# A change to a kernel

A Trainium2 kernel in raw Bass. Each change is traced through the code before it is run; then its result is given, and at the end why.

## The inputs

From the reference program:

~~~python
kernel_name = 'mk_seq_preln_d1_jaxref_r8_2ebc8a'
_drawn_inputs = setup_inputs
def setup_inputs(seed: int=0):
    np.random.seed(seed)
    _w = jnp.asarray
    def _L0_attn_setup():
        import jax, jax.numpy as jnp
        import numpy as np
        HIDDEN = 256
        N_HEADS = 16
        HEAD_DIM = HIDDEN // N_HEADS
        def rotate_half(x):
            x1, x2 = jnp.split(x, 2, axis=-1)
            return jnp.concatenate([-x2, x1], axis=-1)
        key = jax.random.key(seed)
        k0, k1, k2, k3, k4 = jax.random.split(key, 5)
        B, S = (1, 256)
        scale = 1.0 / np.sqrt(HIDDEN)
        return {'hidden_states': jax.random.normal(k0, (B, S, HIDDEN), dtype=jnp.float32), 'Wq': jax.random.normal(k1, (HIDDEN, HIDDEN), dtype=jnp.float32) * scale, 'Wk': jax.random.normal(k2, (HIDDEN, HIDDEN), dtype=jnp.float32) * scale, 'Wv': jax.random.normal(k3, (HIDDEN, HIDDEN), dtype=jnp.float32) * scale, 'Wo': jax.random.normal(k4, (HIDDEN, HIDDEN), dtype=jnp.float32) * scale, 'gate': jnp.zeros((1, N_HEADS, 1, 1), dtype=jnp.float32)}
    _L0_attn_in = _L0_attn_setup()
    def _L0_ffn_setup():
        import jax, jax.numpy as jnp
        import numpy as np
        B, S, D, H = (4, 256, 256, 1024)
        def fwht(x):
            orig_shape = x.shape
            n = orig_shape[-1]
            x = x.reshape(-1, n)
            h = 1
            while h < n:
                xb = x.reshape(-1, n // (2 * h), 2, h)
                a = xb[:, :, 0, :]
                b = xb[:, :, 1, :]
                x = jnp.stack([a + b, a - b], axis=2).reshape(-1, n)
                h *= 2
            scale = jnp.asarray(1.0 / np.sqrt(n), dtype=x.dtype)
            return (x * scale).reshape(orig_shape)
        key = jax.random.key(seed)
        kx, k1, k2, k3 = jax.random.split(key, 4)
        x = jax.random.normal(kx, (B, S, D), dtype=jnp.float32)
        W1 = jax.random.normal(k1, (H, D), dtype=jnp.float32) * (1.0 / np.sqrt(D))
        W2 = jax.random.normal(k2, (D, H), dtype=jnp.float32) * (1.0 / np.sqrt(H))
        W3 = jax.random.normal(k3, (H, D), dtype=jnp.float32) * (1.0 / np.sqrt(D))
        return {'x': x, 'W1': W1, 'W2': W2, 'W3': W3}
    _L0_ffn_in = _L0_ffn_setup()
    _d = {'L0_attn_hidden_states': _L0_attn_in['hidden_states'], 'L0_attn_Wq': _L0_attn_in['Wq'], 'L0_attn_Wk': _L0_attn_in['Wk'], 'L0_attn_Wv': _L0_attn_in['Wv'], 'L0_attn_Wo': _L0_attn_in['Wo'], 'L0_attn_gate': _L0_attn_in['gate'], 'L0_ffn_W1': _L0_ffn_in['W1'], 'L0_ffn_W2': _L0_ffn_in['W2'], 'L0_ffn_W3': _L0_ffn_in['W3']}
    _x0 = _d['L0_attn_hidden_states']
    _d['L0_attn_hidden_states'] = jax.random.normal(jax.random.fold_in(jax.random.key(seed), 1), (4, 256, 256), dtype=_x0.dtype)
    del _x0
    return _d
def setup_inputs(seed=0):
    import zlib
    import numpy as np
    out = dict(_drawn_inputs(seed))
    spreads = {'L0_attn_gate': (0.0, 2.0)}
    factors = {}
    for name, (base, spread) in spreads.items():
        noise = np.random.default_rng([zlib.crc32(name.encode()), seed]).standard_normal(out[name].shape)
        drawn = base * np.exp(spread * noise) if base else spread * noise
        out[name] = jnp.asarray(drawn.astype(out[name].dtype))
    for name, factor in factors.items():
        out[name] = (out[name] * factor).astype(out[name].dtype)
    return out
~~~

## The kernel

This version passes the check below. Parts that the changes do not touch are left out, as marked.

~~~python
from contextlib import ExitStack
import numpy as np
import concourse.bass as bass
from concourse import mybir
F32 = mybir.dt.float32
F32R = mybir.dt.float32r
ALU = mybir.AluOpType
ACT = mybir.ActivationFunctionType
AX = mybir.AxisListType
P = 128
NB, S, D = 4, 256, 256
NH, HD = 16, 16
FF = 1024
TT = S // P
DC = D // P
FC = FF // P
NG = NH // 4
HH = NH // DC
STRIP = 32
VW = HD + 1
ROW_STEP = 8
ROW_AT = (0, 4, 5)
MAXROW = 2
EPS = 1e-5
SCALE = HD ** -0.5
C_ID, C_HAD, C_NEG, C_COS, C_SIN, C_MASK = 0, P, 2 * P, 3 * P, 3 * P + S, 3 * P + 2 * S
NCONST = C_MASK + HH
def shape_constants():
# ... lines 29 to 37 left out
    c[:, C_ID:C_ID + P] = np.eye(P)
    c[:, C_HAD:C_HAD + P] = 1 - 2 * parity
    c[:, C_NEG:C_NEG + P] = 2 * parity - 1
    c[:, C_COS:C_COS + S] = np.cos(angle)
    c[:, C_SIN:C_SIN + S] = np.sin(angle)
    c[:, C_MASK:C_MASK + HH] = (i[:, None] % HH == np.arange(HH)[None, :])
    return c
def build(nc, x, wqT, wkT, wvT, woT, gate, w1T, w3T, w2T, const, out):
    with ExitStack() as ctx:
        def sb(name, shape, dt=F32):
            return ctx.enter_context(nc.sbuf_tensor(name, shape, dt))
        def sem(name):
            return ctx.enter_context(nc.semaphore(name))
        def bank(name):
            return ctx.enter_context(nc.psum_tensor(name, [P, 2, 256], F32))
        score_bank = [bank("score_bank0"), bank("score_bank1")]
        exp_bank = [bank("exp_bank0"), bank("exp_bank1")]
        pv_bank = bank("pv_bank")
        misc_bank = [bank("misc_bank0"), bank("misc_bank1")]
        qk_bank = misc_bank[::-1]
        down_bank = bank("down_bank")
        had_bank = exp_bank + [down_bank, pv_bank]
        v_bank = (down_bank,) + (misc_bank[0],) * (NB - 1)
        xs = sb("xs", [P, NB, TT, D])
        cst = sb("cst", [P, NCONST])
        ident = cst[:, C_ID:C_ID + P]
        had = cst[:, C_HAD:C_HAD + P], cst[:, C_NEG:C_NEG + P]
        cos2 = cst[:, C_COS:C_COS + S].unsqueeze(1).broadcast_to([P, 2, S])
        sin2 = cst[:, C_SIN:C_SIN + S].unsqueeze(1).broadcast_to([P, 2, S])
        mask = cst[:, C_MASK:C_MASK + HH].unsqueeze(2).broadcast_to([P, HH, VW])
        wide_raw = sb("wide_raw", [P, 2, DC, FF])
        narrow_raw = sb("narrow_raw", [P, 2048])
        wqkv_raw = narrow_raw[:, 0:3 * DC * D].rearrange("p (m c n) -> p m c n", m=3, c=DC)
        w2_b = wide_raw[:, 1, :, :].rearrange("p c (k n) -> p (c k) n", n=D)
        den_cols = narrow_raw[:, 0:NG * S]
        rden = narrow_raw[:, NG * S:]
        ffn_work = [wide_raw[:, 0, 0, 256 * k:256 * k + 256] for k in range(3)]
        wqkv_hi = sb("wqkv_hi", [P, 3, DC, D], F32R)
        wqkv_lo = sb("wqkv_lo", [P, 3, DC, D], F32R)
        w13_hi = sb("w13_hi", [P, 2, DC, FF], F32R)
        w13_lo = sb("w13_lo", [P, 2, DC, FF], F32R)
        w2_hi = sb("w2_hi", [P, FC, D], F32R)
        w2_lo = sb("w2_lo", [P, FC, D], F32R)
        wo = sb("wo", [P, NG, D])
        zeros = sb("zeros", [2, S])
# ... lines 83 to 96 left out
        part_lo = sb("part_lo", [P, DC, 2, S], F32R)
        feat = sb("feat", [P, DC, 2, S])
        q_stack = sb("q_stack", [P, NH, S], F32R)
        k_stack = sb("k_stack", [P, NH, S], F32R)
        v_strips = [sb("v_strips0", [P, TT, NH, STRIP]), sb("v_strips1", [P, TT, NH, STRIP])]
        kfT = sb("kfT", [P, TT, D])
        mem = sb("mem", [P, DC, HH, STRIP])
        rowmax_pad = sb("rowmax_pad", [P, P])
        rowmax = rowmax_pad[:, 0:NH * TT].rearrange("p (h t) -> p h t", t=TT)
        nmT_hi = sb("nmT_hi", [TT * NH, P], F32R)
        nmT_lo = sb("nmT_lo", [TT * NH, P], F32R)
        prob = sb("prob", [P, 8, TT, S])
        w2_in_raw = prob[:, 0:4, :, :].rearrange("p a t n -> p (a t) n")
        att = sb("att", [P, NG, S])
        w2_half = att, prod[:, 2:4, :, :].rearrange("p a m n -> p (a m) n")
        lin = wide_raw[:, 0, 1, :].rearrange("p (g n) -> p g n", g=NG)
        inv = sb("inv", [P, NG, S // STRIP])
        ginv = sb("ginv", [P, NG, S // STRIP])
        gcol = sb("gcol", [P, NG])
        gexp = sb("gexp", [P, NG])
        gsum = sb("gsum", [P, NG])
        gate2 = sb("gate2", [P, 2, NG])
        hid_hi = sb("hid_hi", [P, 3, S], F32R)
        hid_lo = sb("hid_lo", [P, 3, S], F32R)
        x_in = [sem(f"x_in{b}") for b in range(NB)]
        wqkv_in = [sem(f"w{m}_in") for m in "qkv"]
        w13_in = [sem("w1_in"), sem("w3_in")]
        (const_in, ident_in, w2_in, wo_in, gate_in, pad_zero, mhalf_set, wo_zero, stack_zero, zeros_set, v_const, mem_zero, wqkv_hi_s, wqkv_lo_s, w13_hi_s, w1_lo_s, w3_lo_s,
         had_ps, had_sb, fly, w2_hi_s, w2_lo_s, gate_exp, gate_s) = [sem(n) for n in (
             "const_in ident_in w2_in wo_in gate_in pad_zero mhalf_set wo_zero stack_zero zeros_set v_const mem_zero wqkv_hi_s wqkv_lo_s w13_hi_s w1_lo_s w3_lo_s "
             "had_ps had_sb fly w2_hi_s w2_lo_s gate_exp gate_s").split()]
        (ln_stats, ln_mv, ln_ve, ln_rstd, ln_xn, hT_ps, hT_hi_s, hT_lo_s, h2T_ps, h2T_hi_s, h2T_lo_s) = [
            sem(n) for n in ("ln_stats ln_mv ln_ve ln_rstd ln_xn hT_ps hT_hi_s hT_lo_s h2T_ps h2T_hi_s h2T_lo_s").split()]
        (qk_ps, v_ps, v_sb, rope_prod, rope_sum, part_hi_s, part_lo_s, neg_s, elu_s, feat_s, kfT_ps,
         kfT_sb, mem_ps, mem_sb, lin_ps, lin_sb) = [sem(n) for n in (
             "qk_ps v_ps v_sb rope_prod rope_sum part_hi_s part_lo_s neg_s elu_s feat_s kfT_ps "
             "kfT_sb mem_ps mem_sb lin_ps lin_sb").split()]
        stack_in = [sem("stack_in0"), sem("stack_in1")]
        (score_ps, rowmax_s, maxT_ps, nm_hi_s, nm_lo_s, maxrow_in, exp_ps, prob_s, pv_group, att_sb, dencol_s,
         inv_s, ginv_s, rden_s, norm_att, norm_lin, comb_s, wo_ps, x2_s) = [sem(n) for n in (
             "score_ps rowmax_s maxT_ps nm_hi_s nm_lo_s maxrow_in exp_ps prob_s pv_group att_sb dencol_s "
             "inv_s ginv_s rden_s norm_att norm_lin comb_s wo_ps x2_s").split()]
        (up_ps, tanh_s, gated_s, hid_s, hid_hi_s, hid_lo_s, down_ps, y_s, y_out) = [sem(n) for n in (
            "up_ps tanh_s gated_s hid_s hid_hi_s hid_lo_s down_ps y_s y_out").split()]
        block = ctx.enter_context(nc.Block())
        ROUNDS = range(-1, NB + 1)
        def hT_bank(b):
            return pv_bank if b == 1 else misc_bank[0]
        def head_bank(b, c):
            return exp_bank[c] if b == 1 else qk_bank[c]
        def chunk(b, c):
            return FC * b + c if 0 <= b < NB else None
        def chunk_bank(n):
            return (exp_bank if n % FC in (7, 0, 1, 2) else score_bank)[n % 2]
        def stack_count(b):
            return 16 * (6 + 7 * b)
        def has(b):
            return 0 <= b < NB
        PIECES = (slice(0, 2), slice(2, 3), slice(3, 4))
        NP = len(PIECES)
        LN_ORDER = []
# ... lines 158 to 163 left out
        LN = {key: n for n, key in enumerate(LN_ORDER)}
        def xn_read(n):
            which, b = LN_ORDER[n]
            return (hT_ps if which == 1 else h2T_ps), b + 1
        def butterfly(engine, s):
            engine.wait_ge(had_sb, 2 * s + 2)
            engine.wait_ge(w3_lo_s, 4)
            i, out_v = (v.rearrange("p (u i) n -> p u i n", i=2) for v in (w2_half[s], w2_b[:, 4 * s:4 * s + 4, :]))
            for k, op in enumerate((ALU.add, ALU.subtract)):
                engine.tensor_tensor(out_v[:, :, k], i[:, :, 0], i[:, :, 1], op).then_inc(fly, 1)
        @block.sync
        def _(sp):
            def xv(ap, b):
                return ap[b].rearrange("(t p) d -> p t d", p=P)
# ... lines 178 to 180 left out
            sp.dma_start(xs[:, 1], xv(x, 1)).then_inc(x_in[1], 16)
            sp.dma_start(w2_in_raw, w2T.rearrange("(c p) n -> p c n", p=P)).then_inc(w2_in, 16)
            for m, w in enumerate((w1T, w3T)):
                sp.dma_start(wide_raw[:, m], w.rearrange("(c p) n -> p c n", p=P)).then_inc(w13_in[m], 16)
            def late_loads():
                for b in range(2, NB):
                    sp.dma_start(xs[:, b], xv(x, b)).then_inc(x_in[b], 16)
                sp.wait_ge(wo_zero, 1)
                for j in range(4):
                    sp.dma_start(wo[STRIP * j:STRIP * j + HD, :, :],
                                 woT.rearrange("(g j e) n -> j e g n", j=4, e=HD)[j]).then_inc(wo_in, 16)
# ... lines 192 to 208 left out
            def load_max(b):
                sp.wait_ge(nm_lo_s, b + 1)
                sp.dma_start(q_stack[MAXROW + 1:MAXROW + 2, :, :].rearrange("o h (t n) -> o (h t) n", t=TT).bitcast(F32),
                             nmT_lo[:].bitcast(F32)).then_inc(maxrow_in, 16)
            def store(b):
                for tt in range(TT):
                    sp.wait_ge(y_s, TT * b + tt + 1)
                    sp.dma_start(out[b, tt * P:tt * P + P], xs[:, b, tt]).then_inc(y_out, 16)
# ... lines 217 to 229 left out
        def _(act):
            act.dma_start(gcol[:], gate).then_inc(gate_in, 16)
            act.dma_start(ident, const[:, 0:P]).then_inc(ident_in, 16)
            act.dma_start(wqkv_raw[:, 2], wvT.rearrange("(c p) n -> p c n", p=P)).then_inc(wqkv_in[2], 16)
            act.dma_start(cst[:, P:], const[:, P:]).then_inc(const_in, 16)
            act.wait_ge(gate_in, 16)
            act.activation(gexp[:], gcol[:], ACT.Exp, scale=-1.0).then_inc(gate_exp, 1)
            def split_wqkv(m):
                act.wait_ge(wqkv_in[m], 16)
                act.activation(wqkv_hi[:, m], wqkv_raw[:, m], ACT.Copy).then_inc(wqkv_hi_s, 1)
            def evac_hT(b):
                act.wait_ge(hT_ps, b + 1)
                if b >= 1:
                    act.wait_ge(v_ps, b)
                act.activation(hT_hi[:], hT_bank(b)[:], ACT.Copy).then_inc(hT_hi_s, 1)
            def split_parts(b, c):
                act.wait_ge(rope_sum, DC * b + c + 1)
                if b >= 1:
                    act.wait_ge(stack_in[c], stack_count(b - 1))
                act.activation(part_hi[:, c], roped[:, c], ACT.Copy).then_inc(part_hi_s, 1)
            def evac_v(b):
                act.wait_ge(v_ps, b + 1)
                if b < 2:
                    act.wait_ge(v_const, 4)
                else:
                    act.wait_ge(pv_group, NG * (b - 1))
                act.activation(v_strips[b % 2][:, :, :, 0:HD],
                               v_bank[b][:].rearrange("p t (h e) -> p t h e", e=HD), ACT.Copy).then_inc(v_sb, 1)
            def exp_elu(b):
                act.wait_ge(neg_s, b + 1)
                act.activation(elu, elu, ACT.Exp).then_inc(elu_s, 1)
            def evac_kfT(b):
                act.wait_ge(kfT_ps, b + 1)
                if b >= 1:
                    act.wait_ge(mem_ps, b)
                act.activation(kfT[:], misc_bank[0][:], ACT.Copy).then_inc(kfT_sb, 1)
            def evac_lin(b, u):
                act.wait_ge(lin_ps, 2 * b + u + 1)
                if b == 0:
                    act.wait_ge(w1_lo_s, 4)
                else:
                    act.wait_ge(comb_s, NP * b)
                act.activation(lin[:, 2 * u:2 * u + 2, :], misc_bank[u][:], ACT.Copy).then_inc(lin_sb, 1)
            def split_max(b):
                act.wait_ge(maxT_ps, b + 1)
                if b >= 1:
                    act.wait_ge(maxrow_in, 32 * b)
                act.activation(nmT_hi[:], pv_bank[0:TT * NH, 0, 0:P], ACT.Copy, scale=-1.0).then_inc(nm_hi_s, 1)
                act.wait_ge(nm_hi_s, b + 1)
                act.dma_start(q_stack[MAXROW:MAXROW + 1, :, :].rearrange("o h (t n) -> o (h t) n", t=TT).bitcast(F32),
                              nmT_hi[:].bitcast(F32)).then_inc(maxrow_in, 16)
            def exp_head(b, h):
                act.wait_ge(exp_ps, NH * b + h + 1)
                if NH * b + h >= 8:
                    act.wait_ge(pv_group, (NH * b + h - 8) // 4 + 1)
                if NH * b + h == 0:
                    act.wait_ge(had_ps, 4)
                act.activation(prob[:, h % 8], exp_bank[h % 2][:], ACT.Exp, scale=SCALE).then_inc(prob_s, 1)
            def evac_att(b, u):
                gs = PIECES[u]
                act.wait_ge(pv_group, NG * b + gs.stop)
                if b >= 1:
                    act.wait_ge(wo_ps, b)
                else:
                    act.wait_ge(fly, 2)
                src = (pv_bank[:], pv_bank[:, 0:1], misc_bank[1][:, 0:1])[u]
                act.activation(att[:, gs, :], src, ACT.Copy).then_inc(att_sb, 1)
            def evac_x2(b):
                act.wait_ge(ln_stats, TT * (LN[(2, b)] + 1))
                act.activation(xs[:, b], pv_bank[:], ACT.Copy).then_inc(x2_s, 1)
            def evac_h2T(b):
                act.wait_ge(h2T_ps, b + 1)
                if b >= 1:
                    act.wait_ge(up_ps, FC * b)
                act.activation(h2T_hi[:], pv_bank[:], ACT.Copy).then_inc(h2T_hi_s, 1)
            def ffn_tanh(n):
                act.wait_ge(up_ps, n + 1)
                if n == 0:
                    act.wait_ge(w1_lo_s, 4)
                if n >= 3:
                    act.wait_ge(hid_hi_s, n - 2)
                    act.wait_ge(hid_lo_s, n - 2)
                act.activation(ffn_work[n % 3], chunk_bank(n)[:, 0, :], ACT.Tanh, scale=0.5).then_inc(tanh_s, 1)
            def split_hid(n):
                act.wait_ge(hid_s, n + 1)
                if n >= 3:
                    act.wait_ge(down_ps, n - 2)
                act.activation(hid_hi[:, n % 3, :], ffn_work[n % 3], ACT.Copy).then_inc(hid_hi_s, 1)
            def ffn_step(n):
                if n is not None:
                    ffn_tanh(n)
                    if n % FC >= 1:
                        split_hid(n - 1)
            def split_wide(m):
                act.wait_ge(w13_in[m], 16)
                act.activation(w13_hi[:, m], wide_raw[:, m], ACT.Copy).then_inc(w13_hi_s, 1)
            def evac_hadamard(u):
                act.wait_ge(had_ps, u + 1)
                if u == 2:
                    act.wait_ge(rope_sum, 2 * DC)
                act.activation(w2_half[u // 2][:, 2 * (u % 2):2 * (u % 2) + 2, :], had_bank[u][:], ACT.Copy, scale=1.0 / 64).then_inc(had_sb, 1)
            def split_w2():
                act.wait_ge(fly, 4)
                act.activation(w2_hi[:], w2_b, ACT.Copy).then_inc(w2_hi_s, 1)
            def load_first_k():
                act.wait_ge(stack_zero, 2)
                for src, ready, s in ((part_hi, part_hi_s, 0), (part_hi, part_hi_s, 1), (part_lo, part_lo_s, 2)):
                    act.wait_ge(ready, 1)
                    act.dma_start(k_stack[ROW_AT[s]:P:ROW_STEP, 0:HH, :].bitcast(F32),
                                  src[:, 0, 1, :].bitcast(F32)).then_inc(stack_in[0], 16)
            split_wqkv(0)
            evac_hT(0)
            split_wqkv(1)
            split_wqkv(2)
            split_parts(0, 0)
            load_first_k()
            evac_hT(1)
            split_parts(0, 1)
            evac_hadamard(0)
            exp_elu(0)
            evac_hadamard(1)
            evac_v(0)
            for m in range(2):
                split_wide(m)
            evac_v(1)
            evac_kfT(0)
            for r in range(0, NB + 1):
                if has(r - 1):
                    evac_x2(r - 1)
                if has(r + 1):
                    split_parts(r + 1, 0)
                if has(r - 2):
                    ffn_tanh(chunk(r - 2, 7))
                if has(r + 1):
                    split_parts(r + 1, 1)
                if r == 0:
                    for u in range(2, 4):
                        evac_hadamard(u)
                if has(r - 2):
                    split_hid(chunk(r - 2, 7))
                if has(r - 1):
                    evac_h2T(r - 1)
                if r >= 1 and has(r + 1):
                    evac_v(r + 1)
                ffn_step(chunk(r - 1, 0))
                ffn_step(chunk(r - 1, 1))
# ... lines 376 to 407 left out
        def _(pool):
# ... lines 409 to 411 left out
            def ln_power(n):
                if n == 0:
                    pool.wait_ge(mhalf_set, 1)
                pool.wait_ge(ln_ve, n + 1)
                if n >= 1:
                    pool.wait_ge(ln_xn, TT * n)
                pool.tensor_tensor(rstd[:], var_eps[:], mhalf[:], ALU.pow).then_inc(ln_rstd, 1)
            def rope_sums(b, c):
                pool.wait_ge(feat_s, b)
                pool.wait_ge(part_hi_s, DC * b)
                pool.wait_ge(part_lo_s, DC * b)
                pool.wait_ge(rope_prod, 4 * b + 2 * c + 2)
                pool.tensor_tensor(roped[:, c], prod[:, 2 * c], prod[:, 2 * c + 1],
                                   (ALU.subtract, ALU.add)[c]).then_inc(rope_sum, 1)
            def low_parts(b):
                for c in range(DC):
                    pool.wait_ge(part_hi_s, DC * b + c + 1)
                    pool.wait_ge(stack_in[c], stack_count(b - 1))
                    pool.tensor_tensor(part_lo[:, c], roped[:, c], part_hi[:, c].bitcast(F32), ALU.subtract).then_inc(part_lo_s, 1)
            def negative_part(b):
                pool.wait_ge(rope_sum, DC * (b + 1))
                pool.tensor_scalar(elu, roped[:], 0.0, None, ALU.min).then_inc(neg_s, 1)
            def hid_low(n):
                if n is None:
                    return
                pool.wait_ge(hid_hi_s, n + 1)
                if n >= 3:
                    pool.wait_ge(down_ps, n - 2)
                pool.tensor_tensor(hid_lo[:, n % 3, :], ffn_work[n % 3], hid_hi[:, n % 3, :].bitcast(F32),
                                   ALU.subtract).then_inc(hid_lo_s, 1)
            def norm_linear(b):
                pool.wait_ge(rden_s, (NP + 1) * b + 1)
                v = lin.rearrange("p g n -> p (g n)")
                pool.tensor_tensor(v, v, rden, ALU.mult).then_inc(norm_lin, 1)
            ln_power(0)
            pool.wait_ge(ln_xn, TT)
            pool.memset(k_stack[:].bitcast(F32), 1.0).then_inc(stack_zero, 1)
            pool.memset(zeros[:], 0.0).then_inc(zeros_set, 1)
            ln_power(1)
            pool.wait_ge(part_lo_s, DC)
            for m, done in enumerate((w1_lo_s, w3_lo_s)):
                pool.wait_ge(w13_hi_s, m + 1)
                for k in range(DC):
                    for cols in (slice(0, 512), slice(512, 1024)):
                        pool.tensor_tensor(w13_lo[:, m, k, cols], wide_raw[:, m, k, cols], w13_hi[:, m, k, cols].bitcast(F32),
                                           ALU.subtract).then_inc(done, 1)
            for r in range(0, NB + 1):
                if has(r + 1):
                    rope_sums(r + 1, 0)
                if has(r - 1):
                    ln_power(LN[(2, r - 1)])
                if has(r + 1):
# ... lines 464 to 474 left out
                hid_low(chunk(r - 1, 1))
                for c in range(2, FC if r == NB else FC - 1):
                    hid_low(chunk(r - 1, c))
                    if c == 3 and has(r + 2):
# ... lines 479 to 481 left out
                if r == 0:
                    pool.wait_ge(w2_hi_s, 1)
                    pool.tensor_tensor(w2_lo[:], w2_b, w2_hi[:].bitcast(F32), ALU.subtract).then_inc(w2_lo_s, 1)
        @block.vector
        def _(dve):
            def zeros_and_ones():
                dve.memset(mem[:], 0.0).then_inc(mem_zero, 1)
                for k in range(2):
                    dve.memset(v_strips[k][:], 0.0).then_inc(v_const, 1)
                dve.memset(rowmax_pad[:, NH * TT:], 0.0).then_inc(pad_zero, 1)
                dve.wait_ge(v_const, 2)
                for k in range(2):
                    dve.memset(v_strips[k][:, :, :, HD:VW], 1.0).then_inc(v_const, 1)
            def ln_statistics(n):
                which, b = LN_ORDER[n]
                if which == 1:
                    dve.wait_ge(x_in[b], 16)
                else:
                    dve.wait_ge(wo_ps, b + 1)
                src = xs[:, b] if which == 1 else pv_bank
                if n >= 1:
                    dve.wait_ge(ln_mv, TT * n)
                for tt in range(TT):
                    dve.bn_stats(stats[:, tt, :], src[:, tt, :]).then_inc(ln_stats, 1)
                if n >= 1:
                    dve.wait_ge(ln_xn, TT * n)
                for tt in range(TT):
                    dve.wait_ge(ln_stats, TT * n + tt + 1)
                    dve.bn_aggr(mv[:, tt, :], stats[:, tt, :]).then_inc(ln_mv, 1)
                dve.wait_ge(ln_mv, TT * (n + 1))
                if n >= 1:
                    dve.wait_ge(ln_rstd, n)
                dve.tensor_scalar(var_eps[:], mv[:, :, 1], EPS, None, ALU.add).then_inc(ln_ve, 1)
            def ln_normalise(n):
                which, b = LN_ORDER[n]
                if which == 2:
                    dve.wait_ge(x2_s, b + 1)
                dve.wait_ge(ln_rstd, n + 1)
                if n >= 1:
                    dve.wait_ge(*xn_read(n - 1))
                for tt in range(TT):
                    dve.tensor_scalar(xn[:, tt, :], xs[:, b, tt, :], mv[:, tt, 0:1], rstd[:, tt:tt + 1],
                                      ALU.subtract, ALU.mult).then_inc(ln_xn, 1)
            def low_hT(b):
                dve.wait_ge(hT_hi_s, b + 1)
                dve.tensor_tensor(hT_lo[:], hT_bank(b)[:], hT_hi[:].bitcast(F32), ALU.subtract).then_inc(hT_lo_s, 1)
            def low_h2T(b):
                dve.wait_ge(h2T_hi_s, b + 1)
                dve.tensor_tensor(h2T_lo[:], pv_bank[:], h2T_hi[:].bitcast(F32), ALU.subtract).then_inc(h2T_lo_s, 1)
            def row_maxima(b, heads):
                for h in heads:
                    n = NH * b + h
                    dve.wait_ge(score_ps, n + 1)
                    if h == 0 and b >= 1:
                        dve.wait_ge(maxT_ps, b)
                    dve.tensor_reduce(rowmax[:, h, :], score_bank[h % 2][:], AX.X, ALU.max).then_inc(rowmax_s, 1)
            def rope_product(b, k):
                if b == 0:
                    dve.wait_ge(const_in, 16)
                else:
                    dve.wait_ge(rope_sum, 2 * b)
                    dve.wait_ge(feat_s, b)
                dve.wait_ge(qk_ps, 2 * (b + 1))
                c, table = ((0, cos2), (1, sin2), (1, cos2), (0, sin2))[k]
                dve.tensor_tensor(prod[:, k], head_bank(b, c)[:], table, ALU.mult).then_inc(rope_prod, 1)
            def first_rope_sum(c):
                dve.wait_ge(rope_prod, 2 * c + 2)
                dve.tensor_tensor(roped[:, c], prod[:, 2 * c], prod[:, 2 * c + 1],
                                  (ALU.subtract, ALU.add)[c]).then_inc(rope_sum, 1)
            def first_low_part(c):
                dve.wait_ge(part_hi_s, c + 1)
                dve.tensor_tensor(part_lo[:, c], roped[:, c], part_hi[:, c].bitcast(F32), ALU.subtract).then_inc(part_lo_s, 1)
            def first_negative_part():
                dve.wait_ge(rope_sum, DC)
                dve.tensor_scalar(elu, roped[:], 0.0, None, ALU.min).then_inc(neg_s, 1)
            def features(b):
                dve.wait_ge(elu_s, b + 1)
                if b >= 1:
                    dve.wait_ge(lin_ps, 2 * b)
                dve.scalar_tensor_tensor(out=feat[:].rearrange("p c m n -> p (c m n)"),
                                         in0=roped[:].rearrange("p c m n -> p (c m n)"), scalar=1.0,
                                         in1=elu.rearrange("p c m n -> p (c m n)"),
                                         op0=ALU.add, op1=ALU.max).then_inc(feat_s, 1)
            def memory_strips(b):
                dve.wait_ge(mem_ps, b + 1)
                if b == 0:
                    dve.wait_ge(mem_zero, 1)
                else:
                    dve.wait_ge(lin_ps, 2 * b)
                for c in range(DC):
                    dve.tensor_tensor(mem[:, c, :, 0:VW],
                                      misc_bank[0][:, c, 0:HH * VW].rearrange("p (h e) -> p h e", e=VW),
                                      mask, ALU.mult).then_inc(mem_sb, 1)
            def weights(b, use):
# ... lines 576 to 579 left out
                if use == 0:
                    dve.wait_ge(lin_sb, 2 * (b + 1))
                    src = lin
                    if b == 0:
                        dve.wait_ge(gate_s, 3)
                    else:
                        dve.wait_ge(ginv_s, n)
# ... lines 587 to 608 left out
            def combine(b, u):
                weights(b, u + 1)
                dve.wait_ge(rden_s, (NP + 1) * b + u + 2)
                gs = PIECES[u]
                piece = att[:, gs, :].rearrange("p g n -> p (g n)")
                dve.tensor_tensor(piece, piece, rden[:, gs.start * S:gs.stop * S], ALU.mult).then_inc(norm_att, 1)
                dve.wait_ge(norm_att, NP * b + u + 1)
                dve.wait_ge(norm_lin, b + 1)
                dve.tensor_tensor(piece, piece, lin[:, gs, :].rearrange("p g n -> p (g n)"), ALU.add).then_inc(comb_s, 1)
            def low_max(b):
                dve.wait_ge(nm_hi_s, b + 1)
                if b >= 1:
                    dve.wait_ge(maxrow_in, 32 * b)
                dve.scalar_tensor_tensor(out=nmT_lo[:], in0=pv_bank[0:TT * NH, 0, 0:P], scalar=-1.0,
                                         in1=nmT_hi[:].bitcast(F32), op0=ALU.mult, op1=ALU.subtract).then_inc(nm_lo_s, 1)
            def ffn_gate(n):
                if n is None:
                    return
                work = ffn_work[n % 3]
                dve.wait_ge(tanh_s, n + 1)
                dve.scalar_tensor_tensor(out=work, in0=work, scalar=1.0, in1=chunk_bank(n)[:, 0, :],
                                         op0=ALU.add, op1=ALU.mult).then_inc(gated_s, 1)
                dve.wait_ge(gated_s, n + 1)
                dve.tensor_tensor(work, work, chunk_bank(n)[:, 1, :], ALU.mult).then_inc(hid_s, 1)
            def second_residual(b):
                dve.wait_ge(down_ps, FC * (b + 1))
                dve.wait_ge(x2_s, b + 1)
                for tt in range(TT):
                    dve.tensor_tensor(xs[:, b, tt], xs[:, b, tt], down_bank[:, tt], ALU.add).then_inc(y_s, 1)
            def gate_weights():
                dve.wait_ge(gate_exp, 1)
                dve.tensor_scalar(gsum[:], gexp[:], 1.0, None, ALU.add).then_inc(gate_s, 1)
                dve.wait_ge(gate_s, 1)
                dve.reciprocal(gate2[:, 1], gsum[:]).then_inc(gate_s, 1)
                dve.wait_ge(gate_s, 2)
                dve.tensor_scalar(gate2[:, 0], gate2[:, 1], -1.0, 1.0, ALU.mult, ALU.add).then_inc(gate_s, 1)
            zeros_and_ones()
            ln_statistics(0)
            ln_normalise(0)
            for m in range(3):
                dve.wait_ge(wqkv_hi_s, m + 1)
                dve.tensor_tensor(wqkv_lo[:, m], wqkv_raw[:, m], wqkv_hi[:, m].bitcast(F32), ALU.subtract).then_inc(wqkv_lo_s, 1)
                if m == 0:
                    low_hT(0)
            ln_statistics(1)
            gate_weights()
            rope_product(0, 0)
            rope_product(0, 1)
            first_rope_sum(0)
            ln_normalise(1)
            first_low_part(0)
            rope_product(0, 2)
            rope_product(0, 3)
            first_rope_sum(1)
            low_hT(1)
            first_low_part(1)
            first_negative_part()
            row_maxima(0, (0, 1))
            for r in range(0, NB + 1):
                for h in range(NH):
                    if has(r) and h >= 2:
                        row_maxima(r, (h,))
                    if h == 2 and has(r - 1):
                        combine(r - 1, 2)
                    if h == 12 and r == 0:
                        memory_strips(0)
                    if h == 2 and r == 0:
                        features(0)
                    k = h - 6 if r == 0 else h - 3
                    if 0 <= k < 4 and has(r + 1):
                        rope_product(r + 1, k)
                    if h == 4 and has(r - 1):
                        ln_statistics(LN[(2, r - 1)])
                    if h == 7:
                        ffn_gate(chunk(r - 2, 7))
                    if h == 5 and has(r - 1):
                        ln_normalise(LN[(2, r - 1)])
                    if h == 9 and has(r - 1):
                        low_h2T(r - 1)
                    if h == 12:
# ... lines 689 to 721 left out
        def _(pe):
            free = {}
            def claim(bank):
                if bank.name in free:
                    pe.wait_ge(*free[bank.name])
                return bank
            def three(out_ap, lhs, rhs, start, stop, **kw):
                pe.matmul(out_ap, lhs[0], rhs[0], start=start, stop=False, **kw)
                pe.matmul(out_ap, lhs[0], rhs[1], start=False, stop=False, **kw)
                return pe.matmul(out_ap, lhs[1], rhs[0], start=False, stop=stop, **kw)
            def transpose_rows(n):
                which, b = LN_ORDER[n]
                done, reader = ((hT_ps, hT_lo_s), (h2T_ps, h2T_lo_s))[which - 1]
                if n == 0:
                    pe.wait_ge(ident_in, 16)
                pe.wait_ge(ln_xn, TT * (n + 1))
                bank = claim(hT_bank(b) if which == 1 else pv_bank)
                for c in range(DC):
                    for tt in range(TT):
                        mm = pe.transpose(bank[:, c, tt * P:tt * P + P], xn[:, tt, c * P:c * P + P], ident)
                mm.then_inc(done, 1)
                free[bank.name] = (reader, b + 1)
            def project_qk(b, part):
                if part == 0:
                    pe.wait_ge(hT_hi_s, b + 1)
                    pe.wait_ge(hT_lo_s, b + 1)
                if part < 2 and b == 0:
                    pe.wait_ge(wqkv_hi_s, part + 1)
                    pe.wait_ge(wqkv_lo_s, part + 1)
                c, m = divmod(part, 2)
                bank = claim(head_bank(b, c)) if m == 0 else head_bank(b, c)
                cols = slice(c * P, c * P + P)
                for k in range(DC):
                    mm = three(bank[:, m, :], (wqkv_hi[:, m, k, cols], wqkv_lo[:, m, k, cols]),
                               (hT_hi[:, k, :], hT_lo[:, k, :]), k == 0, k == DC - 1)
                if m == 1:
                    mm.then_inc(qk_ps, 1)
                free[bank.name] = (rope_prod, 4 * (b + 1))
            def project_v(b, tt):
                if b == 0:
                    pe.wait_ge(wqkv_hi_s, 3)
                    pe.wait_ge(wqkv_lo_s, 3)
                bank = claim(v_bank[b]) if tt == 0 else v_bank[b]
                rows = slice(tt * P, tt * P + P)
                for k in range(DC):
                    mm = three(bank[:, tt, :], (hT_hi[:, k, rows], hT_lo[:, k, rows]),
                               (wqkv_hi[:, 2, k, :], wqkv_lo[:, 2, k, :]), k == 0, k == DC - 1)
                if tt == TT - 1:
                    mm.then_inc(v_ps, 1)
                free[bank.name] = (v_sb, b + 1)
            def scores(b, heads):
                for h in heads:
                    if h % HH == 0:
                        pe.wait_ge(stack_in[h // HH], stack_count(b))
                    bank = claim(score_bank[h % 2])
                    for tt in range(TT):
                        mm = pe.matmul(bank[:, tt, :], q_stack[:, h, tt * P:tt * P + P], k_stack[:, h, :],
                                       start=True, stop=True)
                    mm.then_inc(score_ps, 1)
                    free[bank.name] = (rowmax_s, NH * b + h + 1)
            def transpose_max(b):
                pe.wait_ge(rowmax_s, NH * (b + 1))
                if b == 0:
                    pe.wait_ge(pad_zero, 1)
                bank = claim(pv_bank)
                pe.transpose(bank[:, 0, 0:P], rowmax_pad[:], ident).then_inc(maxT_ps, 1)
                free[bank.name] = (nm_lo_s, b + 1)
            def shifted_scores(b, h):
                if h == 0:
                    pe.wait_ge(maxrow_in, 32 * (b + 1))
                bank = claim(exp_bank[h % 2])
                for tt in range(TT):
                    mm = pe.matmul(bank[:, tt, :], k_stack[:, h, tt * P:tt * P + P], q_stack[:, h, :],
                                   start=True, stop=True)
                mm.then_inc(exp_ps, 1)
                free[bank.name] = (prob_s, NH * b + h + 1)
            def product_v(b, g, tt):
# ... lines 799 to 809 left out
                if tt == TT - 1:
                    mm.then_inc(pv_group, 1)
                free[bank.name] = (att_sb, NP * b + (1, 1, 2, 3)[g])
            def transpose_features(b):
                pe.wait_ge(feat_s, b + 1)
                bank = claim(misc_bank[0])
                for tt in range(TT):
                    for c in range(DC):
                        mm = pe.transpose(bank[:, tt, c * P:c * P + P], feat[:, c, 1, tt * P:tt * P + P], ident)
                mm.then_inc(kfT_ps, 1)
                free[bank.name] = (kfT_sb, b + 1)
            def memory(b):
                pe.wait_ge(kfT_sb, b + 1)
                pe.wait_ge(v_sb, b + 1)
                bank = claim(misc_bank[0])
                for c in range(DC):
                    for tt in range(TT):
                        mm = pe.matmul(bank[:, c, 0:HH * VW], kfT[:, tt, c * P:c * P + P],
                                       v_strips[b % 2][:, tt, HH * c:HH * c + HH, 0:VW],
                                       start=(tt == 0), stop=(tt == TT - 1))
                mm.then_inc(mem_ps, 1)
                free[bank.name] = (mem_sb, 2 * (b + 1))
            def read_memory(b, c):
                pe.wait_ge(mem_sb, 2 * (b + 1))
                bank = claim(misc_bank[c])
                for u in range(2):
                    mm = pe.matmul(bank[:, u, :], mem[:, c, 4 * u:4 * u + 4, :].rearrange("p h e -> p (h e)"),
                                   feat[:, c, 0, :], start=True, stop=True)
                mm.then_inc(lin_ps, 1)
                free[bank.name] = (lin_sb, 2 * b + c + 1)
            def residual_in(b):
                bank = claim(pv_bank)
                for tt in range(TT):
                    pe.matmul(bank[:, tt, :], ident, xs[:, b, tt, :], start=(tt == 0), stop=False, skip_group_check=True)
            def project_out(b, g):
# ... lines 845 to 851 left out
                if g == NG - 1:
                    mm.then_inc(wo_ps, 1)
                free[bank.name] = (x2_s, b + 1)
            def ffn_up(n, m):
# ... lines 856 to 866 left out
                for k in range(DC):
                    for w in (w13_hi, w13_lo):
                        pe.matmul(bank[:, m, :], w[:, m, k, cols], h2T_hi[:, k, :], start=(k == 0 and w is w13_hi), stop=False)
                if m == 0 and c == 0:
                    pe.wait_ge(h2T_lo_s, b + 1)
                for k in range(DC):
                    mm = pe.matmul(bank[:, m, :], w13_hi[:, m, k, cols], h2T_lo[:, k, :], start=False, stop=(k == DC - 1))
                if m == 1:
                    mm.then_inc(up_ps, 1)
                free[bank.name] = (hid_s, n + 1)
            def ffn_down(n):
                if n is None:
                    return
                b, c = divmod(n, FC)
                if n == 0:
                    pe.wait_ge(w2_hi_s, 1)
                    pe.wait_ge(w2_lo_s, 1)
                pe.wait_ge(hid_hi_s, n + 1)
                bank = claim(down_bank) if c == 0 else down_bank
                for tt in range(TT):
                    for w in (w2_hi, w2_lo):
                        pe.matmul(bank[:, tt, :], hid_hi[:, n % 3, tt * P:tt * P + P], w[:, c, :],
                                  start=(c == 0 and tt == 0 and w is w2_hi), stop=False, skip_group_check=True)
                pe.wait_ge(hid_lo_s, n + 1)
                for tt in range(TT):
                    mm = pe.matmul(bank[:, tt, :], hid_lo[:, n % 3, tt * P:tt * P + P], w2_hi[:, c, :],
                                   start=False, stop=(c == FC - 1), skip_group_check=True)
                mm.then_inc(down_ps, 1)
                free[bank.name] = (y_s, TT * (b + 1))
            def hadamard(step):
                u, k, a = step // 4, step // 2 % 2, step % 2
                if step == 0:
                    pe.wait_ge(w2_in, 16)
                    pe.wait_ge(const_in, 16)
                bank = claim(had_bank[u]) if step % 4 == 0 else had_bank[u]
                for b in range(2):
                    flip = (a & u // 2) ^ (b & u % 2)
                    mm = pe.matmul(bank[:, k, :], had[flip], w2_in_raw[:, 4 * a + 2 * b + k, :],
                                   start=(step % 4 == 0 and b == 0), stop=(a == 1 and b == 1), skip_group_check=True)
                if step % 4 == 3:
                    mm.then_inc(had_ps, 1)
                free[bank.name] = (had_sb, u + 1)
            UP_AT = ((),) * 10 + ((0,), (1,), (2,), (3,), (4,), (5,))
            UP_IN_EXP = {0: (4, 0), 1: (4, 1), 3: (5, 0), 4: (5, 1), 8: (6, 0), 11: (6, 1)}
            DOWN_IN_EXP = {2: 2, 7: 3, 12: 4}
            def keep_clock(count):
                zero = mem[:].rearrange("p c h e -> p (c h e)")
                for _ in range(count):
                    pe.matmul(score_bank[0][:], zero[:, 0:P], zero, start=True, stop=True)
            pe.wait_ge(mem_zero, 1)
            keep_clock(5)
            transpose_rows(0)
            keep_clock(1)
            for part in range(4):
                project_qk(0, part)
            for tt in range(TT):
                project_v(0, tt)
            hadamard(0)
            hadamard(1)
            transpose_rows(1)
            for step in range(2, 8):
                hadamard(step)
            scores(0, (0, 1))
            for r in range(0, NB + 1):
                for h in range(NH):
                    if has(r) and h >= 2:
                        scores(r, (h,))
                    if h < 4 and r >= 1 and has(r + 1):
                        project_qk(r + 1, h)
                    if r == 0 and 2 <= h < 6:
                        project_qk(1, h - 2)
                    if r == 0 and h in (6, 7):
                        project_v(1, h - 6)
                    if r == 0 and 6 <= h < 14:
                        hadamard(h + 2)
                    if h == 8 and r == 0:
                        transpose_features(0)
                    if h == 11 and r == 0:
                        memory(0)
                    if h == 0 and has(r - 1):
                        residual_in(r - 1)
                    if 1 <= h < 5 and has(r - 1):
                        project_out(r - 1, h - 1)
                    if h in (9, 10) and r >= 1 and has(r + 1):
                        project_v(r + 1, h - 9)
                    if h == 8 and has(r - 1):
                        transpose_rows(LN[(2, r - 1)])
# ... lines 954 to 995 left out
def kernel(L0_attn_hidden_states, L0_attn_Wq, L0_attn_Wk, L0_attn_Wv, L0_attn_Wo, L0_attn_gate,
# ... lines 997 to 999 left out
    def turned(w):
        return np.ascontiguousarray(np.asarray(w).T)
    def by_dim(w):
        return np.ascontiguousarray(np.asarray(w).T.reshape(D, DC, HH, HD).transpose(0, 1, 3, 2).reshape(D, D))
# ... lines 1004 to 1012 left out
    aps = [nc.dram_tensor(f"in_{n}", a.shape, F32, kind="ExternalInput").ap() for n, a in arrays.items()]
    out = nc.dram_tensor("out_y", (NB, S, D), F32, kind="ExternalOutput").ap()
# ... lines 1015 to 1018 left out
~~~

## The check

Each version is built for the chip and then run in the instruction-level simulator with its race detector on. The run must end, and the outputs must be finite and agree with the reference within bounds. A version can fail by a data race, a semaphore race, a deadlock, NaN or inf, wrong values, a read of memory that it has not written, or a refusal by the build. The simulator fills memory that was never written with NaN and refuses most reads of bytes that still belong to an earlier tile. The race detector takes semaphore waits and drains, with what follows from them, as order. Queue order serves between TensorE's matmuls and transposes, except in the row-tile case below; on another engine it does not order a compute instruction's write after an earlier compute instruction's read, whatever the distance. It also counts as data races, when nothing orders them, two engines on one PSUM bank and 32-partition quadrant, reads included; two matmuls from different row tiles of one tiling mode into one bank and quadrant; and two Pool instructions in which different Q7 cores both read or both write the same 16 partitions, the cores being counted from each operand's start partition. A wait on an engine's compute instruction covers its earlier compute instructions. Most reads of SBUF or PSUM bytes last written under another tensor's name are refused, padding included.

## Change 1, to the kernel above

~~~diff
--- before.py
+++ after.py
@@ -61,7 +61,7 @@
         xs = sb("xs", [P, NB, TT, D])
         cst = sb("cst", [P, NCONST])
         ident = cst[:, C_ID:C_ID + P]
-        had = cst[:, C_HAD:C_HAD + P], cst[:, C_NEG:C_NEG + P]
+        signs = cst[:, C_HAD:C_NEG + P].rearrange("p (s n) -> p s n", s=2)
         cos2 = cst[:, C_COS:C_COS + S].unsqueeze(1).broadcast_to([P, 2, S])
         sin2 = cst[:, C_SIN:C_SIN + S].unsqueeze(1).broadcast_to([P, 2, S])
         mask = cst[:, C_MASK:C_MASK + HH].unsqueeze(2).broadcast_to([P, HH, VW])
@@ -106,6 +106,7 @@
         nmT_hi = sb("nmT_hi", [TT * NH, P], F32R)
         nmT_lo = sb("nmT_lo", [TT * NH, P], F32R)
         prob = sb("prob", [P, 8, TT, S])
+        had_r = sb("had_r", [P, 2, P], F32R)
         w2_in_raw = prob[:, 0:4, :, :].rearrange("p a t n -> p (a t) n")
         att = sb("att", [P, NG, S])
         w2_half = att, prod[:, 2:4, :, :].rearrange("p a m n -> p (a m) n")
@@ -122,9 +123,9 @@
         wqkv_in = [sem(f"w{m}_in") for m in "qkv"]
         w13_in = [sem("w1_in"), sem("w3_in")]
         (const_in, ident_in, w2_in, wo_in, gate_in, pad_zero, mhalf_set, wo_zero, stack_zero, zeros_set, v_const, mem_zero, wqkv_hi_s, wqkv_lo_s, w13_hi_s, w1_lo_s, w3_lo_s,
-         had_ps, had_sb, fly, w2_hi_s, w2_lo_s, gate_exp, gate_s) = [sem(n) for n in (
+         had_r_s, w2r_hi_s, w2r_lo_s, had_ps, had_sb, fly, w2_hi_s, w2_lo_s, gate_exp, gate_s) = [sem(n) for n in (
              "const_in ident_in w2_in wo_in gate_in pad_zero mhalf_set wo_zero stack_zero zeros_set v_const mem_zero wqkv_hi_s wqkv_lo_s w13_hi_s w1_lo_s w3_lo_s "
-             "had_ps had_sb fly w2_hi_s w2_lo_s gate_exp gate_s").split()]
+             "had_r_s w2r_hi_s w2r_lo_s had_ps had_sb fly w2_hi_s w2_lo_s gate_exp gate_s").split()]
         (ln_stats, ln_mv, ln_ve, ln_rstd, ln_xn, hT_ps, hT_hi_s, hT_lo_s, h2T_ps, h2T_hi_s, h2T_lo_s) = [
             sem(n) for n in ("ln_stats ln_mv ln_ve ln_rstd ln_xn hT_ps hT_hi_s hT_lo_s h2T_ps h2T_hi_s h2T_lo_s").split()]
         (qk_ps, v_ps, v_sb, rope_prod, rope_sum, part_hi_s, part_lo_s, neg_s, elu_s, feat_s, kfT_ps,
@@ -331,6 +332,12 @@
             def split_w2():
                 act.wait_ge(fly, 4)
                 act.activation(w2_hi[:], w2_b, ACT.Copy).then_inc(w2_hi_s, 1)
+            def split_signs():
+                act.wait_ge(const_in, 16)
+                act.activation(had_r[:], signs, ACT.Copy).then_inc(had_r_s, 1)
+            def split_w2_raw(k):
+                act.wait_ge(w2_in, 16)
+                act.activation(w2_hi[:, k:FC:2, :], w2_in_raw[:, k:FC:2, :], ACT.Copy).then_inc(w2r_hi_s, 1)
             def load_first_k():
                 act.wait_ge(stack_zero, 2)
                 for src, ready, s in ((part_hi, part_hi_s, 0), (part_hi, part_hi_s, 1), (part_lo, part_lo_s, 2)):
@@ -341,14 +348,17 @@
             evac_hT(0)
             split_wqkv(1)
             split_wqkv(2)
+            split_signs()
+            for k in range(2):
+                split_w2_raw(k)
             split_parts(0, 0)
             load_first_k()
             evac_hT(1)
             split_parts(0, 1)
-            evac_hadamard(0)
+            evac_v(0)
             exp_elu(0)
-            evac_hadamard(1)
-            evac_v(0)
+            for u in range(2):
+                evac_hadamard(u)
             for m in range(2):
                 split_wide(m)
             evac_v(1)
@@ -448,6 +458,13 @@
             pool.memset(k_stack[:].bitcast(F32), 1.0).then_inc(stack_zero, 1)
             pool.memset(zeros[:], 0.0).then_inc(zeros_set, 1)
             ln_power(1)
+            pool.wait_ge(part_lo_s, 1)
+            for k in range(2):
+                pool.wait_ge(w2r_hi_s, k + 1)
+                for a in range(2):
+                    chunks = slice(4 * a + k, 4 * a + 4, 2)
+                    pool.tensor_tensor(w2_lo[:, chunks, :], w2_in_raw[:, chunks, :], w2_hi[:, chunks, :].bitcast(F32),
+                                       ALU.subtract).then_inc(w2r_lo_s, 1)
             pool.wait_ge(part_lo_s, DC)
             for m, done in enumerate((w1_lo_s, w3_lo_s)):
                 pool.wait_ge(w13_hi_s, m + 1)
@@ -541,8 +558,8 @@
                 else:
                     dve.wait_ge(rope_sum, 2 * b)
                     dve.wait_ge(feat_s, b)
-                dve.wait_ge(qk_ps, 2 * (b + 1))
                 c, table = ((0, cos2), (1, sin2), (1, cos2), (0, sin2))[k]
+                dve.wait_ge(qk_ps, 2 * b + (1 if k == 0 else 2))
                 dve.tensor_tensor(prod[:, k], head_bank(b, c)[:], table, ALU.mult).then_inc(rope_prod, 1)
             def first_rope_sum(c):
                 dve.wait_ge(rope_prod, 2 * c + 2)
@@ -651,7 +668,6 @@
                 if m == 0:
                     low_hT(0)
             ln_statistics(1)
-            gate_weights()
             rope_product(0, 0)
             rope_product(0, 1)
             first_rope_sum(0)
@@ -663,6 +679,8 @@
             low_hT(1)
             first_low_part(1)
             first_negative_part()
+            gate_weights()
+            features(0)
             row_maxima(0, (0, 1))
             for r in range(0, NB + 1):
                 for h in range(NH):
@@ -672,8 +690,6 @@
                         combine(r - 1, 2)
                     if h == 12 and r == 0:
                         memory_strips(0)
-                    if h == 2 and r == 0:
-                        features(0)
                     k = h - 6 if r == 0 else h - 3
                     if 0 <= k < 4 and has(r + 1):
                         rope_product(r + 1, k)
@@ -893,17 +909,21 @@
                                    start=False, stop=(c == FC - 1), skip_group_check=True)
                 mm.then_inc(down_ps, 1)
                 free[bank.name] = (y_s, TT * (b + 1))
-            def hadamard(step):
-                u, k, a = step // 4, step // 2 % 2, step % 2
-                if step == 0:
-                    pe.wait_ge(w2_in, 16)
-                    pe.wait_ge(const_in, 16)
-                bank = claim(had_bank[u]) if step % 4 == 0 else had_bank[u]
-                for b in range(2):
-                    flip = (a & u // 2) ^ (b & u % 2)
-                    mm = pe.matmul(bank[:, k, :], had[flip], w2_in_raw[:, 4 * a + 2 * b + k, :],
-                                   start=(step % 4 == 0 and b == 0), stop=(a == 1 and b == 1), skip_group_check=True)
-                if step % 4 == 3:
+            def hadamard(u, k, low):
+                if low:
+                    pe.wait_ge(w2r_lo_s, 2 * k + 2)
+                else:
+                    pe.wait_ge(had_r_s, 1)
+                    pe.wait_ge(w2r_hi_s, k + 1)
+                first = k == 0 and not low
+                bank = claim(had_bank[u]) if first else had_bank[u]
+                part = w2_lo if low else w2_hi
+                for a in range(2):
+                    for b in range(2):
+                        flip = (a & u // 2) ^ (b & u % 2)
+                        mm = pe.matmul(bank[:, k, :], had_r[:, flip, :], part[:, 4 * a + 2 * b + k, :],
+                                       start=(first and a == 0 and b == 0), stop=(low and a == 1 and b == 1), skip_group_check=True)
+                if k == 1 and low:
                     mm.then_inc(had_ps, 1)
                 free[bank.name] = (had_sb, u + 1)
             UP_AT = ((),) * 10 + ((0,), (1,), (2,), (3,), (4,), (5,))
@@ -921,11 +941,17 @@
                 project_qk(0, part)
             for tt in range(TT):
                 project_v(0, tt)
-            hadamard(0)
-            hadamard(1)
+            for k in range(2):
+                for u in range(2):
+                    hadamard(u, k, False)
             transpose_rows(1)
-            for step in range(2, 8):
-                hadamard(step)
+            keep_clock(2)
+            for u in range(2):
+                hadamard(u, 0, True)
+            for k in range(2):
+                hadamard(2, k, False)
+            for u in range(2):
+                hadamard(u, 1, True)
             scores(0, (0, 1))
             for r in range(0, NB + 1):
                 for h in range(NH):
@@ -936,9 +962,11 @@
                     if r == 0 and 2 <= h < 6:
                         project_qk(1, h - 2)
                     if r == 0 and h in (6, 7):
-                        project_v(1, h - 6)
-                    if r == 0 and 6 <= h < 14:
-                        hadamard(h + 2)
+                        hadamard(2, h - 6, True)
+                    if r == 0 and h in (8, 9):
+                        project_v(1, h - 8)
+                    if r == 0 and 9 <= h < 13:
+                        hadamard(3, h % 2 == 0, h >= 11)
                     if h == 8 and r == 0:
                         transpose_features(0)
                     if h == 11 and r == 0:
~~~

### Trace

**Step 1. The hunks.**
- `had` tuple becomes `signs`, a [P,2,128] view of `cst`.
- New `had_r`, [P,2,P] F32R, 1 KiB per partition.
- New semaphores `had_r_s`, `w2r_hi_s`, `w2r_lo_s`; both lists gain them in the same place.
- ACT gains `split_signs` and `split_w2_raw(k)`, writing `had_r` and `w2_hi`.
- ACT order: the splits come after `split_wqkv(2)`; `evac_v(0)` moves ahead of `exp_elu(0)`, and both `evac_hadamard` calls follow.
- Pool gains four subtracts into `w2_lo`, behind `part_lo_s >= 1`.
- `rope_product` waits `qk_ps >= 2b+1` for k = 0.
- DVE: `gate_weights()` and `features(0)` move to just before `row_maxima(0, (0, 1))`.
- `hadamard(u, k, low)` uses F32R hi/lo parts in `exp_bank[0]`, `exp_bank[1]`, `down_bank`, `pv_bank`.
- PE start: new Hadamard order and `keep_clock(2)`.
- PE round 0: `hadamard(2, ...)` at h = 6, 7; `project_v(1, ...)` moves to h = 8, 9; `hadamard(3, ...)` at h = 9 to 12.

**Step 2. Signs and raw split.** Does each new operand have a writer? `signs` reads `cst` columns 128 to 383, loaded by `act.dma_start(cst[:, P:], const[:, P:])`; `act.wait_ge(const_in, 16)` covers it. `split_w2_raw(0)` writes chunks 0,2,4,6 and k = 1 writes 1,3,5,7, after `w2_in` 16. Matmul operands `had_r[:, flip, :]` (128 columns) and `part[:, 4a+2b+k, :]` (256 columns) are both F32R. Chunk numbers at k = 1 are 1,3,5,7, the ones written. Closed by `pe.wait_ge(w2r_hi_s, k + 1)` and `pe.wait_ge(had_r_s, 1)`.

**Step 3. Low part.** Pool `slice(4a+k, 4a+4, 2)` at k = 0 gives 0,2 then 4,6; at k = 1 it gives 1,3 then 5,7. `w2r_lo_s` is 2 after k = 0 and 4 after k = 1, which meets `2 * k + 2`. Pool touches SBUF only. Can its `part_lo_s >= 1` be met? DVE `first_low_part(0)` needs `part_hi_s` 1, from ACT `split_parts(0,0)`, which needs `rope_sum` 1, from DVE earlier in its queue. No cycle.

**Step 4. Reuse of `w2_hi`, `w2_lo` and `prob`.** Could `split_w2` overwrite `w2_hi` while the PE reads it? It waits `fly >= 4`; the butterfly with s = 1 waits `had_sb >= 4`, and the fourth `had_sb` waits `had_ps >= 4`, counted after the last Hadamard matmul. The final Pool write of `w2_lo` follows `w2_hi_s`. The exponent's write of `prob` waits `had_ps >= 4`, which follows `w2r_lo_s` 4 through the PE. All ordered.

**Step 5. PSUM accumulation.** For u = 0 the PE issues k = 0 hi with `start` on its first matmul, then k = 1 hi, k = 0 low, k = 1 low. The Trainium skill's PSUM page states that a first matmul clears the written-bits of the whole 2 KiB bank, so k = 1's first matmul without start overwrites columns 256 to 511 and later ones add. The interleaved groups lie in other banks (`exp_bank[1]`, `pv_bank`, `score_bank[0]`, `down_bank`). `had_ps` comes in order u = 0, 1, 2, 3. Sound.

**Step 6. The claims at the start.** `exp_bank[0]` and `[1]` have no earlier claim. `hadamard(2, 0, False)` claims `down_bank`, freed by `(v_sb, 1)`. ACT reaches `evac_v(0)` after `split_parts(0, 1)`, and `v_ps` 1 precedes on the PE. It no longer sits behind `evac_hadamard(0)`, whose `had_ps` 1 now comes later on the PE than this claim. No cycle here.

**Step 7. `rope_product` with k = 0, b = 0.** It reads `head_bank(0, 0)`, `misc_bank[1]`. Parts 0 and 1 fill it, and `qk_ps` becomes 1 at part 1. Products 1 to 3 wait for 2. For b = 1 the first threshold is 3, again after chunk 0. Fine.

**Step 8. `features(0)` earlier on DVE.** It waits `elu_s` 1; `exp_elu(0)` waits `neg_s` 1, from `first_negative_part()` earlier on DVE. ACT in between waits only for `v_ps` 1 and `v_const` 4, both already possible. `gate_weights` still has its own waits, and precedes every `combine`.

**Step 9. Round 0 on the PE by hand.**
- h = 2 to 5: `project_qk(1, 0..3)` claim `exp_bank[0]`, `[1]`, freed by `had_sb` 1 and 2; ACT evacuates both before `split_wide`.
- h = 6, 7: `hadamard(2, 0, True)` and `(2, 1, True)`; `w2r_lo_s` 2 and 4 are met and `had_ps` becomes 3.
- h = 8: `if r == 0 and h in (8, 9): project_v(1, h - 8)` runs tt = 0. `v_bank[1]` is `misc_bank[0]`. Its claim waits `(rope_prod, 4)`, met by DVE at the start. The increment `if tt == TT - 1: mm.then_inc(v_ps, 1)` does not run. The line after it, `free[bank.name] = (v_sb, b + 1)`, is unconditional and leaves `misc_bank[0]` at `(v_sb, 2)`.
- Still h = 8, later in the body: `if h == 8 and r == 0: transpose_features(0)`. It waits `feat_s` 1, met, then runs `bank = claim(misc_bank[0])`, which issues `pe.wait_ge(v_sb, 2)`.

Who raises `v_sb` to 2? Only `evac_v(1)`, which begins `act.wait_ge(v_ps, b + 1)`, that is 2.
`v_ps` stands at 1, from `project_v(0, 1)`. The second increment belongs to `project_v(1, 1)` at h = 9, behind this wait in the PE's own queue.

**Step 10. Does anything break that cycle?** `v_sb` is incremented by the ACT copy in `evac_v` alone, and `v_ps` by `project_v` alone among the printed lines. The names are fresh semaphores with no other increment shown. `claim` waits whenever the name is in `free`, and the same name was stored a few instructions earlier. Before the change both halves were issued at h = 6 and 7, ahead of the transpose at h = 8, so `v_ps` reached 2 first. Now the PE waits on ACT and ACT waits on a later PE instruction, on every schedule. ACT stands at `evac_v(1)`, so `evac_kfT(0)` and the exponents never run either.

**Step 11. Remaining places.** Had the second half of `project_v` come, it would also have written a bank holding transposed features; that point is never reached. `hadamard(3, ...)` at h = 9 to 12 gives (0, hi), (1, hi), (0, low), (1, low), with `pv_bank` freed by `(hT_lo_s, 2)`. `keep_clock(2)` writes `score_bank[0]` before any score, on one queue. The 1 KiB growth cannot be set against a total, as some buffers are in omitted lines.

**Step 12. Weighing.** Steps 2 to 8 show no race or missing write before h = 8 of round 0. Step 9 is a cycle certain on every schedule: PE waits `v_sb >= 2`, ACT waits `v_ps >= 2`, and the increment lies behind the PE's wait. The forecast is that the run stops in a deadlock.

Verdict before the run: it deadlocks (chance of passing: 3 in 100).

### Result

The version deadlocked.

~~~text
DeadlockException: Deadlock detected!
simulate(): machine quiescent with 31 timeline(s) still parked — deadlock:
  core 0 I-1095: parked on SemWait { wait: SyncWait { sync_type: semaphore, id: 165, ant_name: Some("score_ps"), wait_mode: sem_ge_imm, wait_value: Some(10), wait_reg: None }, receive_overhead_ns: 7 }
  core 0 I-1984: parked on SemWait { wait: SyncWait { sync_type: semaphore, id: 149, ant_name: Some("v_sb"), wait_mode: sem_ge_imm, wait_value: Some(2), wait_reg: None }, receive_overhead_ns: 29 }
  core 0 I-217: parked on SemWait { wait: SyncWait { sync_type: semaphore, id: 148, ant_name: Some("v_ps"), wait_mode: sem_ge_imm, wait_value: Some(2), wait_reg: None }, receive_overhead_ns: 4 }
  core 0 I-813: parked on SemWait { wait: SyncWait { sync_type: semaphore, id: 150, ant_name: Some("rope_prod
~~~

## Trying a fix

Step 9 found this: I-1984 waits `v_sb` 2 in `transpose_features(0)`; I-217 waits `v_ps` 2 in `evac_v(1)`. DVE's `score_ps` 10 wait follows; the `rope_prod` line is cut. Both `project_v(1, ...)` halves must precede the claim; h = 7, 8 does this, leaving other claims in place.

~~~diff
--- before.py
+++ after.py
@@ -964,6 +964,6 @@
                     if r == 0 and h in (6, 7):
                         hadamard(2, h - 6, True)
-                    if r == 0 and h in (8, 9):
-                        project_v(1, h - 8)
+                    if r == 0 and h in (7, 8):
+                        project_v(1, h - 7)
                     if r == 0 and 9 <= h < 13:
                         hadamard(3, h % 2 == 0, h >= 11)
~~~

`project_v(1, 1)` now comes at h = 8 ahead of the transpose in the loop body, so `v_ps` reaches 2 without the PE waiting on ACT, and `evac_v(1)` can raise `v_sb` to 2. The first half still claims `misc_bank[0]` behind `rope_prod` 4. No buffer or count is added. The rest of the Hadamard order, its operand hand-offs and lines left out may still hide a second fault, but the printed waits close, so a pass is likely. Chance of passing: 87 in 100.

The patched version passed the check.

The pass confirms the cycle and bears out steps 2 to 8 in the simulator; the patched version was not run on a chip. The patch cures the fault and adds no wait. The PE still waits on ACT before `v_ps` reaches 2, for example for `had_sb` 1 and 2 in the claims of `project_qk(1, ...)`; what is gone is the wait for `v_sb` 2 ahead of the second half. It gives up one trip of the later place for `project_v(1, ...)`; the Hadamard order stays. Holding `project_v` at h = 8, 9 and moving `transpose_features(0)` to h = 9, where its call follows the second half, would be another mend, untested.

## Why change 1 failed

The deciding rule is in the code: a wait cannot be met by an increment queued behind it. The kernel before the change issued both halves of `project_v(1, ...)` at h = 6, 7, ahead of the claim. The Trainium skill's TensorE page lets only LDWEIGHTS move ahead, with matmuls in program order, so a chip would hang too (not run).

The trace in hindsight. The forecast was right, and by the real cause. Steps 9 and 10 decided it, and they hold: the parked waits and the pass of the patched version confirm them.

Step 11's side remark, that the second half would also overwrite transposed features, is moot in the patched version, which issues both halves before the transpose. That version keeps the rest of the change, so its pass in the simulator bears out steps 2 to 8 there. The 1 KiB space question, left open because some buffers are unprinted, is settled for the build by the same pass.

To carry over. When a producer split over several loop trips increments its semaphore only on the last part but registers the bank's release on every part, check that no other claim of that bank is issued between the parts.
